# A change to a kernel

A Trainium2 kernel in raw Bass. Each change is traced through the code before it is run; then its result is given, and at the end why.

## The inputs

From the reference program:

~~~python
kernel_name = 'mk_vit_tower_d1_tok_img768_r4_3629e8'
~~~

The reference program's inputs, by name, type and shape:

~~~text
x: float32 [8, 3, 128, 128]
L0_tok_W: float32 [192, 768]
L0_tok_b: float32 [192]
L0_attn_Wq: float32 [192, 192]
L0_attn_bq: float32 [192]
L0_attn_Wk: float32 [192, 192]
L0_attn_bk: float32 [192]
L0_attn_Wv: float32 [192, 192]
L0_attn_bv: float32 [192]
L0_attn_Wo: float32 [192, 192]
L0_attn_bo: float32 [192]
L0_ffn_gate_w: float32 [32, 192]
L0_ffn_W1: float32 [32, 192, 512]
L0_ffn_b1: float32 [32, 512]
L0_ffn_W2: float32 [32, 512, 512]
L0_ffn_b2: float32 [32, 512]
L0_ffn_W3: float32 [32, 512, 64]
L0_ffn_b3: float32 [32, 64]
L0_ffn_Wl: float32 [32, 64, 192]
L0_ffn_bl: float32 [32, 192]
~~~

## The kernel

This version passes the check below. Parts that the changes do not touch are left out, as marked.

~~~python
from contextlib import ExitStack
import concourse.bass as bass
from concourse import mybir
F32 = mybir.dt.float32
BF16 = mybir.dt.bfloat16
I32 = mybir.dt.int32
U32 = mybir.dt.uint32
ALU = mybir.AluOpType
ACT = mybir.ActivationFunctionType
AX = mybir.AxisListType
P = 128
TOKENS, D = 512, 192
TILES = TOKENS // P
SEQ = 64
FEAT = 768
KT = FEAT // P
HEADS, HD = 12, 16
D0, D1 = 128, 64
H0, H1 = D0 // HD, D1 // HD
HP = HEADS // 2
VC = 2 * (HD + 1)
E, HID, BOT = 32, 512, 64
HT = HID // P
UNITS = E // 2
CAP = 64
EXTRA = 2 * TOKENS // CAP
NOWHERE = float(1 << 20)
RING = 4
W1C, W2C, W3C = 3 * HID, 2 * HT * HID, 2 * HT * BOT
LO, HI = W1C, W2C + W3C + D
WC = LO + HI
EPS = 1e-5
LAG = 3.0
(AT_LN1, AT_XNT, AT_QKV, AT_BIAS, AT_ROPE, AT_QKT, AT_SCORES, AT_SOFT, AT_PT, AT_VALUES, AT_ATT,
 AT_PROJECT, AT_LN2, AT_X2T, AT_GATE, AT_CHOOSE, AT_RANK, AT_SLOT) = (
    2.5, 5, 6, 8.5, 9.5, 12, 15, 16.5, 19, 21, 23, 26, 28, 30, 32, 33, 35, 36)
C_ID, C_TRI, C_CAUS, C_COS, C_SIN, C_M0, C_M1, C_IOTA, C_PAIR = range(9)
C_COLS = [P, P, SEQ, 2 * HD, 2 * HD, H0, H1, E, UNITS]
C_AT = [sum(C_COLS[:i]) for i in range(len(C_COLS) + 1)]
NC_ = C_AT[-1]
def vit_layer(nc, xp_d, wt_d, wqk_d, wv_d, wo_d, gate_d, rows_d, bv_d, consts_d, experts_d,
              b12_d, b3_d, bl_d, out_d):
    slots_d = nc.dram_tensor("slots_d", ((UNITS + EXTRA) * P, D), F32, kind="Internal").ap()
    results_d = nc.dram_tensor("results_d", ((UNITS + EXTRA) * P, D), F32, kind="Internal").ap()
    ctx = ExitStack()
    with ctx:
        def sb(name, shape, dt=F32):
            return ctx.enter_context(nc.sbuf_tensor(name, shape, dt))
        def sem(name):
            return ctx.enter_context(nc.semaphore(name))
        ring = sb("ring", [P, RING, WC])
        cst = sb("cst", [P, NC_])
        def const(i):
            return cst[:, C_AT[i]:C_AT[i + 1]]
        ident = const(C_ID)
        xp = sb("xp", [P, TILES, KT * P])
        wt = sb("wt", [P, KT, D])
# ... lines 58 to 64 left out
        b3 = sb("b3", [P, UNITS])
        bl = sb("bl", [E, D])
        identb = sb("identb", [P, P], BF16)
        causb = sb("causb", [P, H0, SEQ], BF16)
        trib = sb("trib", [P, P], BF16)
        onesb = sb("onesb", [P, P], BF16)
        halfneg = sb("halfneg", [P, 1])
        h = sb("h", [P, TILES, D])
        stats = sb("stats", [P, TILES, 6])
        mv = sb("mv", [P, TILES, 2])
        rstd = sb("rstd", [P, TILES])
        xn = sb("xn", [P, 2, D])
        xnT = sb("xnT", [P, 2, 2, P])
        qkb = sb("qkb", [P, 2, 2 * D])
        rcos = sb("rcos", [P, 2, 2 * D])
        rsin = sb("rsin", [P, 2 * D])
        rot = sb("rot", [P, 2, 2 * D])
        qT = sb("qT", [P, 2, 2, P])
        kx0 = sb("kx0", [P, 2, 2, H0 * SEQ])
        kx1 = sb("kx1", [P, 2, 2, H1 * SEQ])
        vbd = sb("vbd", [P, TILES, 2, HP * VC])
        smax = sb("smax", [P, 2, HEADS])
        ssub = sb("ssub", [P, HEADS * SEQ])
        prob = sb("prob", [P, 2, HEADS * SEQ])
        pT = sb("pT", [P, 2, HP * P])
        rden = sb("rden", [P, 2, HEADS])
        att = sb("att", [P, 2, D])
        attT = sb("attT", [P, 2, 2, P])
        h2 = sb("h2", [P, TILES, D])
        xn2 = sb("xn2", [P, TILES, D])
        xn2T = sb("xn2T", [P, 2, 2, P])
        lg = sb("lg", [P, TILES, E])
        s4 = sb("s4", [P, 8, TILES])
        top = sb("top", [P, TILES, 8])
        topi = sb("topi", [P, TILES, 8], U32)
        topf = sb("topf", [P, TILES, 2])
        oh = sb("oh", [P, TILES, 2, E])
        ohb = sb("ohb", [P, TILES, E], BF16)
        rtmp = kx0[:].rearrange("p a i n -> p (a i n)")
        ohr = rtmp[:, 0:TILES * 2 * E].rearrange("p (t k e) -> p t k e", t=TILES, k=2)
        gs, ge, prb, wd = (rtmp[:, i * P:(i + 1) * P].rearrange("p (t e) -> p t e", e=E) for i in range(2, 6))
        rank2 = sb("rank2", [P, TILES, 2])
        slot2 = sb("slot2", [P, 5, TILES, 2])
# ... lines 108 to 110 left out
        sl = sb("sl", [P, TILES, 2], I32)
        w12 = sb("w12", [P, 2, TILES])
        cnti = sb("cnti", [P, E], I32)
        xtra = sb("xtra", [P, 6, UNITS])
        bext = sb("bext", [P, E])
        xcount = sb("xcount", [1, EXTRA])
        xlist = sb("xlist", [1, EXTRA + 1], I32)
        y0 = prob[:, 0, :].rearrange("p (t d) -> p t d", t=TILES)
        wdT = prob[0:E, 1, 0:TILES * P].rearrange("p (t n) -> p t n", t=TILES)
        xtab = prob[0:1, 1, TILES * P:TILES * P + EXTRA * UNITS].rearrange("p (j u) -> p j u", j=EXTRA)
        blank = sb("blank", [P, D])
        xs = kx1[:].rearrange("p a i n -> p (a i n)")[:, 0:RING * D].rearrange("p (s c) -> p s c", s=RING)
        after_wt = wt[:].rearrange("p k d -> p (k d)")
        xm = after_wt[:, 0:2 * P].rearrange("p (b s) -> p b s", b=2)
        ob = after_wt[:, 2 * P:2 * P + RING * D].rearrange("p (b d) -> p b d", b=RING)
        picked = rtmp[:, 0:2 * TILES * D].rearrange("p (t k d) -> p t k d", t=TILES, k=2)
        xt = sb("xt", [P, 2, P])
        pre1, pre2, hb1, hb2, h1T_, h2T_ = (
            xp[:].rearrange("p t k -> p (t k)")[:, i * HID:(i + 1) * HID] for i in range(6))
        h1T, h2T = (v.rearrange("p (k s) -> p k s", k=HT) for v in (h1T_, h2T_))
        zbd = sb("zbd", [P, P])
        held = sb("held", [1, 1])
        bank = [ctx.enter_context(nc.psum_tensor(f"bank{i}", [P, 512], F32)) for i in range(8)]
        s_xp = [sem(f"s_xp{t}") for t in range(TILES)]
        s_wt, s_cst, s_rows, s_wqkv, s_late = map(sem, ("s_wt", "s_cst", "s_rows", "s_wqkv", "s_late"))
        s_lo = [sem(f"s_lo{i}") for i in range(RING)]
        s_hi = [sem(f"s_hi{i}") for i in range(RING)]
        s_set = sem("s_set")
        s_cast = sem("s_cast")
        s_v = sem("s_v")
        s_blank, s_scat, s_spill, s_out = map(sem, ("s_blank", "s_scat", "s_spill", "s_out"))
        s_xs = [sem(f"s_xs{i}") for i in range(RING)]
        (embedded, h_done, st1, rs1, xn_done, xnt_ps, xnt_done, qk_ps, v_ps, qkb_done, cos_done, v_done,
         rot_done, qt_ps, kt_ps, qt_done, kx1_done, kx0_done, sc_ps, sub_done, exp_done, pt_ps, pt_done,
         pv_ps, att_done, at_ps, at_done, wo_ps, hbo_done, st2, rs2, xn2_done, x2_ps, x2_done,
         lg_ps, lg_done, out_done) = (sem(n) for n in (
             "embedded h_done st1 rs1 xn_done xnt_ps xnt_done qk_ps v_ps qkb_done cos_done v_done "
             "rot_done qt_ps kt_ps qt_done kx1_done kx0_done sc_ps sub_done exp_done pt_ps pt_done "
             "pv_ps att_done at_ps at_done wo_ps hbo_done st2 rs2 xn2_done x2_ps x2_done "
             "lg_ps lg_done out_done").split())
        gsub, gexp, oh_done, rank_ps, rank_read, first_done, slot_done, xlist_done, wd_done, wdt_ps, wdt_done, bl_ps, y0_done = (
            sem(n) for n in ("gsub gexp oh_done rank_ps rank_read first_done slot_done xlist_done wd_done wdt_ps wdt_done "
                             "bl_ps y0_done").split())
        (x_ps, x_done, l1_ps, c1_done, ta_ps, a1_done, g1_done, l2_ps, c2_done, tb_ps, a2_done, g2_done,
# ... lines 155 to 161 left out
        def in_order(stages):
            return [(fn, t) for _, t, fn in sorted(((t * LAG + at, t, fn) for fn, at in stages for t in range(TILES)),
                                                   key=lambda x: x[:2])]
        @block.sync
        def _(sp):
            def load_lo(pair, s):
                sp.dma_start(ring[:, s, 0:LO], experts_d[pair, :, 0:LO]).then_inc(s_lo[s], 16)
            def load_hi(pair, s):
                sp.dma_start(ring[:, s, LO:WC], experts_d[pair, :, LO:WC]).then_inc(s_hi[s], 16)
            def load_rows(unit_, s):
                sp.dma_start(xs[:, s, :], by_unit[:, bass.ds(unit_, 1), :].rearrange("p u c -> p (u c)"))\
                    .then_inc(s_xs[s], 16)
# ... lines 174 to 191 left out
            for u in range(RING):
                load_lo(u, u)
                load_hi(u, u)
                if u == 1:
                    sp.wait_ge(s_set, 10)
                    zeros = blank[:].unsqueeze(1).to_broadcast([P, UNITS, D])
                    sp.dma_start(by_unit[:, 0:UNITS, :], zeros).then_inc(s_blank, 16)
# ... lines 199 to 204 left out
            def store(unit_, s):
                sp.dma_start(results_d.rearrange("(u p) c -> p u c", p=P)[:, bass.ds(unit_, 1), :]
                             .rearrange("p u c -> p (u c)"), ob[:, s, :]).then_inc(s_ob[s], 16)
# ... lines 208 to 226 left out
            for s in range(1, RING):
                sp.wait_ge(o_done, UNITS - RING + 1 + s)
                store(UNITS - RING + s, s)
            with sp.If(extra > 1):
                with sp.Fori(1, extra) as j:
                    pair = sp.value_load(xlist[0:1, bass.ds(j, 1)], min_val=0, max_val=UNITS - 1)
                    sp.wait_ge(o_done, j + UNITS)
# ... lines 234 to 236 left out
                    load_hi(pair, 0)
            with sp.If(extra > 0):
                sp.wait_ge(o_done, extra + UNITS)
                store(extra + (UNITS - 1), 0)
            for t in range(TILES):
                sp.wait_ge(out_done, t + 1)
                sp.dma_start(out_d.rearrange("(t p) d -> p t d", p=P)[:, t, :], y0[:, t, :]).then_inc(s_out, 16)
            sp.wait_ge(s_out, 16 * TILES)
        @block.gpsimd
        def _(pool):
            finished = []
            def done(ins, signal):
                ins.then_inc(signal, 1)
                finished.append(signal)
                pool.wait_ge(signal, finished.count(signal))
            done(pool.memset(vbd[:], 0.0), s_set)
            vr = vbd[:].rearrange("p t i (c v) -> p (t i c) v", v=VC)
            done(pool.memset(vr[0:64, :, HD:HD + 1], 1.0), s_set)
            done(pool.memset(vr[64:P, :, VC - 1:VC], 1.0), s_set)
            done(pool.memset(halfneg[:], -0.5), s_set)
            done(pool.memset(qT[D1:P, :, 1, :], 0.0), s_set)
            done(pool.memset(kx1[D1:P], 0.0), s_set)
            done(pool.memset(blank[:], 0.0), s_set)
            done(pool.memset(onesb[:], 1.0), s_set)
            done(pool.memset(xt[:], 0.0), s_set)
            done(pool.memset(zbd[:], 0.0), s_set)
            for s in range(RING):
                done(pool.memset(held[:], 0.0), s_ob[s])
            def inverse_root(t, stat, ready):
                pool.wait_ge(stat, t + 1)
                done(pool.tensor_scalar(rstd[:, t:t + 1], mv[:, t, 1:2], EPS, None, ALU.add), s_pool)
                done(pool.tensor_tensor(rstd[:, t:t + 1], rstd[:, t:t + 1], halfneg[:], ALU.pow), ready)
            def ln1(t):
                inverse_root(t, st1, rs1)
            def rope_cos(t):
                pool.wait_ge(qkb_done, t + 1)
                if t >= 2:
                    pool.wait_ge(rot_done, t - 1)
                done(pool.tensor_tensor(rcos[:, t % 2, :].rearrange("p (a n d) -> p a n d", a=2, d=HD),
                                   qkb[:, t % 2, :].rearrange("p (a n d) -> p a n d", a=2, d=HD),
                                   const(C_COS).rearrange("p (a d) -> p a d", a=2).unsqueeze(2)
                                   .to_broadcast([P, 2, HEADS, HD]), ALU.mult), cos_done)
            def hbo_add(t):
                pool.wait_ge(xn_done, t + 1)
                done(pool.tensor_tensor(h[:, t, :], h[:, t, :], rows[:, 3 * D:4 * D], ALU.add), hbo_done)
            def ln2(t):
                inverse_root(t, st2, rs2)
            def dispatch(t):
                pool.wait_ge(first_done, t + 1)
                pool.wait_ge(xn2_done, t + 1)
                if t == 0:
                    pool.wait_ge(s_blank, 48)
                for k in range(2):
                    pool.indirect_dma_start(slots_d, bass.IndirectOffsetOnAxis(ap=first_sl[:, t, k:k + 1], axis=0),
                                            xn2[:, t, :], None, bounds_check=UNITS * P - 1, oob_is_err=False)\
                        .then_inc(s_scat, 16)
            pool.wait_ge(s_rows, 16)
# ... lines 294 to 297 left out
            pool.wait_ge(xlist_done, 1)
            extra = pool.value_load(xlist[0:1, EXTRA:EXTRA + 1], min_val=0, max_val=EXTRA)
            with pool.If(extra > 0):
                for t in range(TILES):
                    for k in range(2):
                        pool.indirect_dma_start(slots_d, bass.IndirectOffsetOnAxis(ap=spill_sl[:, t, k:k + 1], axis=0),
                                                xn2[:, t, :], None, bounds_check=(UNITS + EXTRA) * P - 1,
                                                oob_is_err=False).then_inc(s_spill, 16)
            for s in range(1, RING):
                pool.wait_ge(s_ob[s], 1 + 16 * (UNITS // RING))
            pool.wait_ge(s_ob[0], extra * 16 + (1 + 16 * (UNITS // RING)))
            pool.tensor_tensor(held[:], halfneg[0:1, :], halfneg[0:1, :], ALU.add).then_inc(s_pool, 1)
            pool.wait_ge(y0_done, 1)
            for t in range(TILES):
                for k in range(2):
                    pool.indirect_dma_start(picked[:, t, k, :], None, results_d,
                                            bass.IndirectOffsetOnAxis(ap=sl[:, t, k:k + 1], axis=0))\
                        .then_inc(s_pick[t], 16)
        @block.scalar
        def _(act):
            act.wait_ge(s_cst, 16)
            act.activation(identb[:], ident, ACT.Copy)
            act.activation(trib[:], const(C_TRI), ACT.Copy)
            act.activation(causb[:], const(C_CAUS).unsqueeze(1).to_broadcast([P, H0, SEQ]),
                           ACT.Copy).then_inc(s_cast, 1)
            act.wait_ge(s_set, 10)
            def copies(dst, src_bank, t, ready, done):
                act.wait_ge(ready, t + 1)
                act.activation(dst[:, t % 2, 0, :], src_bank[:, 0:P], ACT.Copy)
                act.activation(dst[0:D1, t % 2, 1, :], src_bank[0:D1, P:2 * P], ACT.Copy).then_inc(done, 1)
            def xn_t(t):
                if t >= 2:
                    act.wait_ge(v_ps, t - 1)
                copies(xnT, bank[2], t, xnt_ps, xnt_done)
            def q_t(t):
                if t >= 2:
                    act.wait_ge(sc_ps, t - 1)
                copies(qT, bank[6], t, qt_ps, qt_done)
                for n in range(H1):
                    last = act.activation(
                        kx1[0:D1, t % 2].rearrange("p i (n s) -> p i n s", s=SEQ)[:, :, n, :],
                        bank[6][0:D1, 2 * P:3 * P].rearrange("p (i s) -> p i s", s=SEQ),
                        ACT.Copy, scale=const(C_M1)[0:D1, n:n + 1])
                last.then_inc(kx1_done, 1)
            def exp_s(t):
                if t >= 2:
                    act.wait_ge(pt_ps, t - 1)
                act.wait_ge(sub_done, t + 1)
                act.activation(prob[:, t % 2, :], ssub[:], ACT.Exp).then_inc(exp_done, 1)
            def p_t(t):
                if t >= 2:
                    act.wait_ge(pv_ps, t - 1)
                act.wait_ge(pt_ps, t + 1)
                act.activation(pT[:, t % 2, 0:4 * P], bank[2][:], ACT.Copy)
                act.activation(pT[:, t % 2, 4 * P:6 * P], bank[3][:, 0:2 * P], ACT.Copy).then_inc(pt_done, 1)
            def att_t(t):
                if t >= 2:
                    act.wait_ge(wo_ps, t - 1)
                copies(attT, bank[6], t, at_ps, at_done)
            def xn2_t(t):
                if t >= 2:
                    act.wait_ge(lg_ps, t - 1)
                copies(xn2T, bank[2], t, x2_ps, x2_done)
            for stage, t in in_order([(xn_t, AT_XNT), (q_t, AT_QKT), (exp_s, AT_SOFT), (p_t, AT_PT),
                                      (att_t, AT_ATT), (xn2_t, AT_X2T)]):
                stage(t)
            act.wait_ge(gsub, 1)
            act.activation(ge, gs, ACT.Exp).then_inc(gexp, 1)
            def copy_1(u):
                act.wait_ge(l1_ps, u + 1)
                act.activation(pre1[:], bank[1][:], ACT.Copy).then_inc(c1_done, 1)
            def copy_2(u):
                act.wait_ge(l2_ps, u + 1)
                act.activation(pre2[:], bank[2][:], ACT.Copy).then_inc(c2_done, 1)
            def gelu_1(u):
                act.wait_ge(a1_done, u + 1)
                act.activation(h1T_, hb1[:], ACT.Gelu).then_inc(g1_done, 1)
            def gelu_2(u):
                act.wait_ge(a2_done, u + 1)
                act.activation(h2T_, hb2[:], ACT.Gelu).then_inc(g2_done, 1)
            def unit(u, more):
                copy_2(u)
                if more:
                    copy_1(u + 1)
                gelu_2(u)
                if more:
                    gelu_1(u + 1)
            copy_1(0)
            gelu_1(0)
            with act.Fori(0, UNITS - 1) as u:
                unit(u, True)
            unit(UNITS - 1, False)
            act.wait_ge(xlist_done, 1)
            extra = act.value_load(xlist[0:1, EXTRA:EXTRA + 1], min_val=0, max_val=EXTRA)
            with act.If(extra > 0):
                with act.Fori(0, extra) as j:
                    copy_1(j + UNITS)
                    gelu_1(j + UNITS)
                    copy_2(j + UNITS)
                    gelu_2(j + UNITS)
        @block.vector
        def _(dve):
            chain = [0]
            def link(ins):
                chain[0] += 1
                ins.then_inc(s_v, 1)
                dve.wait_ge(s_v, chain[0])
            def ln1_a(t):
                dve.wait_ge(embedded, t + 1)
                ins = dve.tensor_tensor(h[:, t, :], bank[t % 2][:, 0:D], rows[:, 0:D], ALU.add)
                ins.then_inc(h_done, 1)
                dve.wait_ge(h_done, t + 1)
                link(dve.bn_stats(stats[:, t, :], h[:, t, :]))
                dve.bn_aggr(mv[:, t, :], stats[:, t, :]).then_inc(st1, 1)
            def ln1_b(t):
                dve.wait_ge(rs1, t + 1)
                if t >= 2:
                    dve.wait_ge(xnt_ps, t - 1)
                dve.wait_ge(st1, t + 1)
                dve.tensor_scalar(xn[:, t % 2, :], h[:, t, :], mv[:, t, 0:1], rstd[:, t:t + 1],
                                  ALU.subtract, ALU.mult).then_inc(xn_done, 1)
            def qkv(t):
                dve.wait_ge(qk_ps, t + 1)
# ... lines 421 to 434 left out
            def rope(t):
# ... lines 436 to 447 left out
                if t >= 2:
                    dve.wait_ge(kt_ps, t - 1)
                dve.tensor_tensor(rot[:, t % 2, :], rcos[:, t % 2, :], rsin[:], ALU.add).then_inc(rot_done, 1)
            def keys(t):
                dve.wait_ge(kt_ps, t + 1)
                if t >= 2:
                    dve.wait_ge(sc_ps, t - 1)
                for i in range(2):
                    last = dve.tensor_tensor(
                        kx0[:, t % 2, i, :].rearrange("p (n s) -> p n s", s=SEQ),
                        bank[7][:, i * SEQ:(i + 1) * SEQ].unsqueeze(1).to_broadcast([P, H0, SEQ]),
                        const(C_M0).unsqueeze(2).to_broadcast([P, H0, SEQ]), ALU.mult)
                last.then_inc(kx0_done, 1)
            def scores(t):
# ... lines 462 to 471 left out
                dve.tensor_tensor(out[:, H0:HEADS, :], s1, m[:, H0:HEADS].unsqueeze(2).to_broadcast([P, H1, SEQ]),
                                  ALU.subtract).then_inc(sub_done, 1)
            def attend(t):
                dve.wait_ge(pv_ps, t + 1)
                pv = bank[4][:, 0:HP * VC].rearrange("p (n v) -> p n v", v=HD + 1)
                if t >= 2:
                    dve.wait_ge(at_ps, t - 1)
                link(dve.reciprocal(rden[:, t % 2, :], pv[:, :, HD]))
                dve.tensor_tensor(att[:, t % 2, :].rearrange("p (n d) -> p n d", d=HD), pv[:, :, 0:HD],
                                  rden[:, t % 2, :].unsqueeze(2).to_broadcast([P, HEADS, HD]), ALU.mult)\
                    .then_inc(att_done, 1)
            def ln2_a(t):
                dve.wait_ge(wo_ps, t + 1)
                dve.wait_ge(hbo_done, t + 1)
                link(dve.tensor_tensor(h2[:, t, :], bank[0][:, 0:D], h[:, t, :], ALU.add))
                link(dve.bn_stats(stats[:, t, :], h2[:, t, :]))
                dve.bn_aggr(mv[:, t, :], stats[:, t, :]).then_inc(st2, 1)
            def ln2_b(t):
                dve.wait_ge(rs2, t + 1)
                dve.wait_ge(st2, t + 1)
                dve.tensor_scalar(xn2[:, t, :], h2[:, t, :], mv[:, t, 0:1], rstd[:, t:t + 1],
                                  ALU.subtract, ALU.mult).then_inc(xn2_done, 1)
            iota = const(C_IOTA)
            def choose(t):
                dve.wait_ge(lg_ps, t + 1)
                dve.tensor_copy(lg[:, t, :], bank[5][:, 0:E]).then_inc(lg_done, 1)
                dve.wait_ge(lg_done, t + 1)
                link(dve.max(top[:, t, :], lg[:, t, :]))
                link(dve.max_index(topi[:, t, :], top[:, t, :], lg[:, t, :]))
                link(dve.tensor_copy(topf[:, t, :], topi[:, t, 0:2]))
                link(dve.tensor_tensor(oh[:, t], iota.unsqueeze(1).to_broadcast([P, 2, E]),
                                       topf[:, t, :].unsqueeze(2).to_broadcast([P, 2, E]), ALU.is_equal))
                dve.tensor_tensor(ohb[:, t, :], oh[:, t, 0, :], oh[:, t, 1, :], ALU.add).then_inc(oh_done, 1)
            def place(t):
                dve.wait_ge(rank_ps, t + 1)
                if t == 0:
                    dve.wait_ge(sc_ps, TILES)
                dve.tensor_tensor(ohr[:, t], bank[7][:, 0:E].unsqueeze(1).to_broadcast([P, 2, E]),
                                  oh[:, t], ALU.mult).then_inc(rank_read, 1)
                dve.wait_ge(rank_read, t + 1)
                link(dve.tensor_reduce(rank2[:, t, :], ohr[:, t], AX.X, ALU.add))
                dve.tensor_scalar(slot2[:, 0, t, :], rank2[:, t, :], float(CAP), NOWHERE, ALU.is_ge, ALU.mult)
# ... lines 514 to 518 left out
            dve.wait_ge(s_cst, 16)
            dve.wait_ge(s_set, 10)
            dve.wait_ge(s_wqkv, 96)
            for stage, t in in_order([(ln1_a, AT_LN1), (ln1_b, AT_XNT - 0.5), (qkv, AT_BIAS), (rope, AT_ROPE),
# ... lines 523 to 538 left out
            incl_ = src
            link(dve.tensor_tensor(xtab, incl_[0:1, :].unsqueeze(1).to_broadcast([1, EXTRA, UNITS]),
                                   iota[0:1, 0:EXTRA].unsqueeze(2).to_broadcast([1, EXTRA, UNITS]), ALU.is_le))
            link(dve.tensor_reduce(xcount[:], xtab, AX.X, ALU.add))
            link(dve.tensor_scalar(xcount[:], xcount[:], float(UNITS - 1), None, ALU.min))
            dve.tensor_copy(xlist[:, 0:EXTRA], xcount[:])
            link(dve.tensor_copy(xlist[:, EXTRA:EXTRA + 1], incl_[0:1, UNITS - 1:UNITS]))
            base = xtra[:, 4, :]
            dve.memset(base[:, 0:1], 0.0)
            link(dve.tensor_copy(base[:, 1:UNITS], incl_[:, 0:UNITS - 1]))
            link(dve.tensor_tensor(base, base, const(C_PAIR), ALU.subtract))
            for e in range(2):
                last = dve.tensor_scalar(bext[:].rearrange("p (u e) -> p u e", e=2)[:, :, e], base,
                                         float(UNITS - 1), float(P), ALU.add, ALU.mult)
            link(last)
            beyond, plain, jump, round_, away = (slot2[:, i] for i in range(5))
            dve.tensor_copy(rounds[:], rank2[:])
            link(dve.tensor_tensor(ohr, bext[:].unsqueeze(1).unsqueeze(1).to_broadcast(both), oh[:], ALU.mult))
            dve.tensor_scalar(rounds[:], rounds[:], 6, 6, ALU.logical_shift_right, ALU.logical_shift_left)
            dve.tensor_scalar(beyond, rank2[:], float(CAP), None, ALU.is_ge)
            link(dve.tensor_reduce(jump, ohr, AX.X, ALU.add))
            link(dve.tensor_tensor(round_, rounds[:], jump, ALU.add))
            dve.tensor_scalar(away, beyond, -NOWHERE, NOWHERE, ALU.mult, ALU.add)
            link(dve.tensor_tensor(round_, round_, beyond, ALU.mult))
            link(dve.tensor_tensor(plain, plain, round_, ALU.add))
            dve.tensor_copy(sl[:], plain)
            dve.tensor_tensor(spill_sl[:], plain, away, ALU.add).then_inc(xlist_done, 1)
            m, z, rz, den = (s4[:, i, :] for i in range(4))
            m = top[:, :, 0]
            dve.tensor_tensor(gs, lg[:], m.unsqueeze(2).to_broadcast(wide), ALU.subtract).then_inc(gsub, 1)
            dve.wait_ge(gexp, 1)
            link(dve.tensor_reduce(z, ge, AX.X, ALU.add))
            link(dve.reciprocal(rz, z))
            link(dve.tensor_tensor(prb, ge, rz.unsqueeze(2).to_broadcast(wide), ALU.mult))
            link(dve.tensor_tensor(ohr, prb.unsqueeze(2).to_broadcast(both), oh[:], ALU.mult))
            for k in range(2):
                last = dve.tensor_reduce(w12[:, k, :], ohr[:, :, k, :], AX.X, ALU.add)
            link(last)
            link(dve.tensor_tensor(den, w12[:, 0, :], w12[:, 1, :], ALU.add))
            link(dve.tensor_scalar(den, den, 1e-20, None, ALU.add))
            link(dve.reciprocal(rz, den))
            link(dve.tensor_tensor(w12[:], w12[:], rz.unsqueeze(1).to_broadcast([P, 2, TILES]), ALU.mult))
            for k in range(2):
                last = dve.tensor_tensor(ohr[:, :, k, :], oh[:, :, k, :], w12[:, k, :].unsqueeze(2)
                                         .to_broadcast(wide), ALU.mult)
            link(last)
            dve.tensor_tensor(wd, ohr[:, :, 0, :], ohr[:, :, 1, :], ALU.add).then_inc(wd_done, 1)
            dve.wait_ge(wdt_ps, 1)
            dve.tensor_copy(prob[0:E, 1, 0:TILES * P], bank[6][0:E, :]).then_inc(wdt_done, 1)
            dve.wait_ge(bl_ps, 1)
            for t in range(TILES):
                last = dve.tensor_tensor(y0[:, t, :], bank[t // 2 + 2][:, (t % 2) * D:(t % 2 + 1) * D],
                                         h2[:, t, :], ALU.add)
            last.then_inc(y0_done, 1)
            def rows_in(u, b):
                dve.wait_ge(x_ps, u + 1)
                dve.tensor_copy(xm[:, b, :], bank[0][:, 64:64 + P])
                dve.tensor_copy(xt[0:64, b, 0:64], bank[0][0:64, 0:64])
                dve.tensor_copy(xt[64:P, b, 64:P], bank[0][64:P, P + 64:2 * P]).then_inc(x_done, 1)
            def add_bias(u, pair, k, out, bank_, ready, done):
                dve.wait_ge(ready, u + 1)
                dve.tensor_tensor(out[:].rearrange("p (k s) -> p k s", s=CAP),
                                  bank_[:].rearrange("p (k s) -> p k s", s=CAP),
                                  pair_bias(pair, k).to_broadcast([P, 2 * HT, CAP]), ALU.add).then_inc(done, 1)
            def pair_bias(pair, k):
                return b12[:, bass.ds(pair, 1), k, :].rearrange("p u k -> p (u k)").unsqueeze(2)
            def bottle(u, pair):
                dve.wait_ge(l3_ps, u + 1)
                for half in range(2):
                    q = slice(64 * half, 64 * half + 64)
                    last = dve.tensor_scalar(zbd[q, q], bank[5][q, 0:CAP], b3[q, bass.ds(pair, 1)], None, ALU.add)
                last.then_inc(z_done, 1)
            def results(u, s, sent):
                dve.wait_ge(o_ps, u + 1)
                dve.wait_ge(s_ob[s], sent)
                dve.tensor_copy(ob[:, s, :], bank[6][:, 0:D]).then_inc(o_done, 1)
            def unit(g, s, more, more2):
                u = g * RING + s
                add_bias(u, u, 1, hb2, bank[4], tb_ps, a2_done)
                if more:
                    add_bias(u + 1, u + 1, 0, hb1, bank[3], ta_ps, a1_done)
                bottle(u, u)
                if more2:
                    rows_in(u + 2, s % 2)
                results(u, s, g * 16 + 1)
            dve.wait_ge(s_late, 16 * 7)
            rows_in(0, 0)
            rows_in(1, 1)
            add_bias(0, 0, 0, hb1, bank[3], ta_ps, a1_done)
            with dve.Fori(0, UNITS // RING - 1) as g:
                for s in range(RING):
                    unit(g, s, True, True)
            for s in range(RING):
                unit(UNITS // RING - 1, s, s + 1 < RING, s + 2 < RING)
            dve.wait_ge(xlist_done, 1)
            extra = dve.value_load(xlist[0:1, EXTRA:EXTRA + 1], min_val=0, max_val=EXTRA)
            with dve.If(extra > 0):
                with dve.Fori(0, extra) as j:
                    pair = dve.value_load(xlist[0:1, bass.ds(j, 1)], min_val=0, max_val=UNITS - 1)
                    u = j + UNITS
                    rows_in(u, 0)
                    add_bias(u, pair, 0, hb1, bank[3], ta_ps, a1_done)
                    add_bias(u, pair, 1, hb2, bank[4], tb_ps, a2_done)
                    bottle(u, pair)
                    results(u, 0, j * 16 + (1 + 16 * (UNITS // RING)))
            for t in range(TILES):
                dve.wait_ge(s_pick[t], 16 * 2)
                for k in range(2):
                    last = dve.scalar_tensor_tensor(y0[:, t, :], picked[:, t, k, :], w12[:, k, t:t + 1], y0[:, t, :],
                                                    ALU.mult, ALU.add)
                    last.then_inc(out_done, 1) if k else link(last)
        @block.tensor
        def _(pe):
            mm, tr = nc.tensor.matmul, nc.tensor.transpose
            def channels_t(src, out_bank):
                tr(out_bank[:, 0:P], src[:, 0:D0], ident)
                return tr(out_bank[0:D1, P:2 * P], src[:, D0:D], ident)
            def embed(t):
                pe.wait_ge(s_xp[t], 16)
                if t >= 2:
                    pe.wait_ge(h_done, t - 1)
                for k in range(KT):
                    last = mm(bank[t % 2][:, 0:D], xp[:, t, k * P:(k + 1) * P], wt[:, k, :],
                              start=k == 0, stop=k == KT - 1)
                last.then_inc(embedded, 1)
            def xn_t(t):
                pe.wait_ge(xn_done, t + 1)
                if t >= 1:
                    pe.wait_ge(xnt_done, t)
                channels_t(xn[:, t % 2, :], bank[2]).then_inc(xnt_ps, 1)
# ... lines 669 to 683 left out
            def qk_t(t):
                pe.wait_ge(rot_done, t + 1)
                if t >= 1:
                    pe.wait_ge(kx1_done, t)
                    pe.wait_ge(kx0_done, t)
                r = rot[:, t % 2, :]
                channels_t(r[:, 0:D], bank[6])
                tr(bank[6][0:D1, 2 * P:3 * P], r[:, D + D0:2 * D], ident).then_inc(qt_ps, 1)
                tr(bank[7][:, 0:P], r[:, D:D + D0], ident).then_inc(kt_ps, 1)
            def scores(t):
                if t == 0:
# ... lines 695 to 713 left out
            def p_t(t):
                pe.wait_ge(xnt_done, TILES) if t == 0 else pe.wait_ge(pt_done, t)
                pe.wait_ge(exp_done, t + 1)
                for c in range(HP):
                    last = tr(bank[2 + c // 4][:, (c % 4) * P:(c % 4 + 1) * P],
                              prob[:, t % 2, c * P:(c + 1) * P], ident)
                last.then_inc(pt_ps, 1)
# ... lines 721 to 734 left out
            def att_t(t):
                pe.wait_ge(kx1_done, TILES) if t == 0 else pe.wait_ge(at_done, t)
                pe.wait_ge(att_done, t + 1)
                channels_t(att[:, t % 2, :], bank[6]).then_inc(at_ps, 1)
            def project(t):
                if t == 0:
                    pe.wait_ge(sub_done, TILES)
                    pe.wait_ge(s_late, 16 * 7)
                else:
                    pe.wait_ge(st2, t)
                pe.wait_ge(at_done, t + 1)
                mm(bank[0][:, 0:D], attT[:, t % 2, 0, :], wo0[:], start=True, stop=False)
                mm(bank[0][:, 0:D], attT[0:D1, t % 2, 1, :], wo1[:], start=False, stop=True).then_inc(wo_ps, 1)
            def xn2_t(t):
                pe.wait_ge(pt_done, TILES) if t == 0 else pe.wait_ge(x2_done, t)
                pe.wait_ge(xn2_done, t + 1)
                channels_t(xn2[:, t, :], bank[2]).then_inc(x2_ps, 1)
            def gate(t):
                pe.wait_ge(v_done, TILES) if t == 0 else pe.wait_ge(lg_done, t)
                pe.wait_ge(x2_done, t + 1)
                o = bank[5][:, 0:E]
                mm(o, xn2T[:, t % 2, 0, :], g0[:], start=True, stop=False)
                mm(o, xn2T[0:D1, t % 2, 1, :], g1[:], start=False, stop=True).then_inc(lg_ps, 1)
            def rank(t):
                pe.wait_ge(kx0_done, TILES) if t == 0 else pe.wait_ge(rank_read, t)
                pe.wait_ge(oh_done, t + 1)
                o = bank[7][:, 0:E]
                for t2 in range(t + 1):
                    last = mm(o, trib[:] if t2 == t else onesb[:], ohb[:, t2, :], start=t2 == 0, stop=t2 == t)
                last.then_inc(rank_ps, 1)
            pe.wait_ge(s_wt, 16)
            pe.wait_ge(s_cst, 16)
            pe.wait_ge(s_wqkv, 96)
            for stage, t in in_order([(embed, 0), (xn_t, AT_XNT), (qkv, AT_QKV), (qk_t, AT_QKT), (scores, AT_SCORES),
                                      (p_t, AT_PT), (values, AT_VALUES), (att_t, AT_ATT), (project, AT_PROJECT),
                                      (xn2_t, AT_X2T), (gate, AT_GATE), (rank, AT_RANK)]):
                stage(t)
            pe.wait_ge(att_done, TILES)
            for t in range(TILES):
                last = mm(bank[4][:, 0:E], onesb[:], ohb[:, t, :], start=t == 0,
                          stop=t == TILES - 1)
            last.then_inc(rank_ps, 1)
            pe.wait_ge(wd_done, 1)
            pe.wait_ge(at_done, TILES)
            for t in range(TILES):
                last = tr(bank[6][0:E, t * P:(t + 1) * P], wd[:, t, :], ident)
            last.then_inc(wdt_ps, 1)
            pe.wait_ge(wdt_done, 1)
            for t in range(TILES):
                last = mm(bank[t // 2 + 2][:, (t % 2) * D:(t % 2 + 1) * D], wdT[:, t, :], bl[:],
                          start=True, stop=True)
            last.then_inc(bl_ps, 1)
            def rows_t(u, s, arrived):
                pe.wait_ge(s_xs[s], arrived)
                pe.wait_ge(x_done, u)
                tr(bank[0][:, 0:P], xs[:, s, 0:D0], ident)
                tr(bank[0][:, P:2 * P], xs[:, s, D1:D], ident).then_inc(x_ps, 1)
            def w1(s, c):
                return ring[:, s, c * HID:(c + 1) * HID]
            def layer_1(u, s, b, arrived):
                pe.wait_ge(x_done, u + 1)
                pe.wait_ge(s_lo[s], arrived)
                mm(bank[1][0:64, :], xm[:, b, 64:P], w1(s, 0), start=True, stop=False, skip_group_check=True)
                mm(bank[1][64:P, :], xm[:, b, 0:64], w1(s, 1), start=True, stop=False, skip_group_check=True)
                mm(bank[1][:], xt[:, b, :], w1(s, 2), start=False, stop=True, skip_group_check=True)\
                    .then_inc(l1_ps, 1)
            def hidden_t(u, pre, out_bank, ready, done):
                pe.wait_ge(ready, u + 1)
                for k in range(HT):
                    last = tr(out_bank[:, k * P:(k + 1) * P], pre[:, k * P:(k + 1) * P], ident)
                last.then_inc(done, 1)
            def layer_2(u, s, arrived):
                pe.wait_ge(s_hi[s], arrived)
                pe.wait_ge(g1_done, u + 1)
                for k in range(HT):
                    for half in range(2):
                        q = slice(64 * half, 64 * half + 64)
                        c = LO + (half * HT + k) * HID
                        last = mm(bank[2][q, :], h1T[:, k, q], ring[:, s, c:c + HID], start=k == 0,
                                  stop=k == HT - 1)
                last.then_inc(l2_ps, 1)
            def layer_3(u, s):
                pe.wait_ge(g2_done, u + 1)
                for half in range(2):
                    q = slice(64 * half, 64 * half + 64)
                    for k in range(HT):
                        c = LO + W2C + (half * HT + k) * BOT
                        last = mm(bank[5][q, 0:CAP], ring[:, s, c:c + BOT], h2T[:, k, q], start=k == 0,
                                  stop=k == HT - 1)
                last.then_inc(l3_ps, 1)
            def layer_4(u, s):
                pe.wait_ge(z_done, u + 1)
                mm(bank[6][:, 0:D], zbd[:], ring[:, s, WC - D:WC], start=True, stop=True).then_inc(o_ps, 1)
            def unit(g, s, more, more2):
                u = g * RING + s
                def arrival(ahead):
                    return (g + (s + ahead) // RING) * 16 + 16
                layer_2(u, s, arrival(0))
                if more:
                    nxt = (s + 1) % RING
                    layer_1(u + 1, nxt, nxt % 2, arrival(1))
                hidden_t(u, pre2, bank[4], c2_done, tb_ps)
                if more:
                    hidden_t(u + 1, pre1, bank[3], c1_done, ta_ps)
                layer_3(u, s)
                if more2:
                    rows_t(u + 2, (s + 2) % RING, arrival(2))
                layer_4(u, s)
            pe.wait_ge(y0_done, 1)
            rows_t(0, 0, 16)
            rows_t(1, 1, 16)
            layer_1(0, 0, 0, 16)
            hidden_t(0, pre1, bank[3], c1_done, ta_ps)
            with pe.Fori(0, UNITS // RING - 1) as g:
                for s in range(RING):
                    unit(g, s, True, True)
            for s in range(RING):
                unit(UNITS // RING - 1, s, s + 1 < RING, s + 2 < RING)
            pe.wait_ge(xlist_done, 1)
            extra = pe.value_load(xlist[0:1, EXTRA:EXTRA + 1], min_val=0, max_val=EXTRA)
            with pe.If(extra > 0):
                with pe.Fori(0, extra) as j:
                    u = j + UNITS
                    arrived = j * 16 + (UNITS // RING + 1) * 16
                    rows_t(u, 0, arrived)
                    layer_1(u, 0, 0, arrived)
                    hidden_t(u, pre1, bank[3], c1_done, ta_ps)
                    layer_2(u, 0, arrived)
                    hidden_t(u, pre2, bank[4], c2_done, tb_ps)
                    layer_3(u, 0)
                    layer_4(u, 0)
def kernel(**inputs):
    import numpy as np
    import concourse.bacc as bacc
    from concourse.bass_utils import run_bass_kernel_spmd
    a = {k: np.asarray(v) for k, v in inputs.items()}
    x = a["x"].reshape(TILES, 2, 3, 8, 16, 8, 16).transpose(0, 4, 6, 2, 1, 3, 5)
    x = x.reshape(TILES, KT, P, P).transpose(0, 2, 1, 3).reshape(TILES, P, KT * P)
    wt = a["L0_tok_W"].T.reshape(KT, P, D).transpose(1, 0, 2)
    wqk = np.concatenate([a["L0_attn_Wq"].T, a["L0_attn_Wk"].T], 1)
    wv = a["L0_attn_Wv"].T.reshape(D, HP, 2, HD).transpose(0, 2, 1, 3).reshape(D, D)
    bv = a["L0_attn_bv"].reshape(HP, 2, HD).transpose(1, 0, 2).reshape(2, HP * HD)
    rows = np.concatenate([a["L0_tok_b"], a["L0_attn_bq"], a["L0_attn_bk"], a["L0_attn_bo"]])
    w1 = a["L0_ffn_W1"].reshape(UNITS, 2, D, HID)
    tails = np.concatenate([w1[:, 0, 0:D1], w1[:, 1, D0:D]], 1)
    w2 = a["L0_ffn_W2"].reshape(UNITS, 2, HT, P, HID).transpose(0, 3, 1, 2, 4).reshape(UNITS, P, W2C)
    w3 = a["L0_ffn_W3"].reshape(UNITS, 2, HT, P, BOT).transpose(0, 3, 1, 2, 4).reshape(UNITS, P, W3C)
    wl = a["L0_ffn_Wl"].reshape(UNITS, 2 * BOT, D)
    experts = np.concatenate([w1[:, 0, D1:D], w1[:, 1, 0:D0], tails, w2, w3, wl], 2)
    def by_hidden(b):
        return b.reshape(UNITS, 2, HT, P).transpose(3, 0, 2, 1).reshape(P, UNITS, HT * 2)
    b12 = np.stack([by_hidden(a["L0_ffn_b1"]), by_hidden(a["L0_ffn_b2"])], 2)
    b3 = a["L0_ffn_b3"].reshape(UNITS, 2 * BOT).T
    c = np.zeros((P, NC_), np.float32)
    def put(i, v):
        c[:, C_AT[i]:C_AT[i + 1]] = v
    p = np.arange(P)
    put(C_ID, p[:, None] == p[None, :])
    put(C_TRI, p[:, None] < p[None, :])
    put(C_CAUS, np.where(np.arange(SEQ)[None, :] > (p % SEQ)[:, None], -1e30, 0.0))
    inv = (1.0 / 10000.0 ** (np.arange(0, HD, 2, dtype=np.float32) / np.float32(HD))).astype(np.float32)
    ang = (p % SEQ).astype(np.float32)[:, None] * inv[None, :]
    cos, sin = np.cos(ang), np.sin(ang)
    scale = 1.0 / np.sqrt(np.float32(HD))
    cos2, sin2 = np.concatenate([cos, cos], 1), np.concatenate([-sin, sin], 1)
    put(C_COS, np.concatenate([cos2 * scale, cos2], 1))
    put(C_SIN, np.concatenate([sin2 * scale, sin2], 1))
    put(C_M0, (p // HD)[:, None] == np.arange(H0)[None, :])
    put(C_M1, (p // HD)[:, None] == np.arange(H1)[None, :])
    put(C_IOTA, np.arange(E)[None, :])
    put(C_PAIR, np.arange(UNITS)[None, :])
    arrays = {"xp": x, "wt": wt, "wqk": wqk, "wv": wv, "wo": a["L0_attn_Wo"].T, "gate": a["L0_ffn_gate_w"].T,
              "rows": rows, "bv": bv, "consts": c, "experts": experts, "b12": b12, "b3": b3,
              "bl": a["L0_ffn_bl"]}
    arrays = {f"in_{k}": np.ascontiguousarray(v) for k, v in arrays.items()}
    nc = bacc.Bacc("TRN2", target_bir_lowering=False, num_devices=1)
    args = [nc.dram_tensor(k, v.shape, F32, kind="ExternalInput").ap() for k, v in arrays.items()]
    out = nc.dram_tensor("out", (TOKENS, D), F32, kind="ExternalOutput").ap()
    vit_layer(nc, *args, out)
    r = run_bass_kernel_spmd(nc, [arrays], core_ids=[0])
    return r.results[0]["out"].reshape(TILES * 2, SEQ, D)
~~~

## The check

Each version is built for the chip and then run in the instruction-level simulator with its race detector on. The run must end, and the outputs must be finite and agree with the reference within bounds. A version can fail by a data race, a semaphore race, a deadlock, NaN or inf, wrong values, a read of memory that it has not written, or a refusal by the build. The simulator fills memory that was never written with NaN and refuses most reads of bytes that still belong to an earlier tile.

## Change 1, to the kernel above

~~~diff
--- before.py
+++ after.py
@@ -30,6 +30,7 @@
 LO, HI = W1C, W2C + W3C + D
 WC = LO + HI
 EPS = 1e-5
+WARM_1, WARM_2 = 22, 12
 LAG = 3.0
 (AT_LN1, AT_XNT, AT_QKV, AT_BIAS, AT_ROPE, AT_QKT, AT_SCORES, AT_SOFT, AT_PT, AT_VALUES, AT_ATT,
  AT_PROJECT, AT_LN2, AT_X2T, AT_GATE, AT_CHOOSE, AT_RANK, AT_SLOT) = (
@@ -75,8 +76,8 @@
         rstd = sb("rstd", [P, TILES])
         xn = sb("xn", [P, 2, D])
         xnT = sb("xnT", [P, 2, 2, P])
-        qkb = sb("qkb", [P, 2, 2 * D])
-        rcos = sb("rcos", [P, 2, 2 * D])
+        qk_area = sb("qk_area", [P, 4, 2 * D])
+        qkb, rcos = qk_area[:, 0:2], qk_area[:, 2:4]
         rsin = sb("rsin", [P, 2 * D])
         rot = sb("rot", [P, 2, 2 * D])
         qT = sb("qT", [P, 2, 2, P])
@@ -123,7 +124,7 @@
         after_wt = wt[:].rearrange("p k d -> p (k d)")
         xm = after_wt[:, 0:2 * P].rearrange("p (b s) -> p b s", b=2)
         ob = after_wt[:, 2 * P:2 * P + RING * D].rearrange("p (b d) -> p b d", b=RING)
-        picked = rtmp[:, 0:2 * TILES * D].rearrange("p (t k d) -> p t k d", t=TILES, k=2)
+        picked = qk_area[:].rearrange("p t (k d) -> p t k d", k=2)
         xt = sb("xt", [P, 2, P])
         pre1, pre2, hb1, hb2, h1T_, h2T_ = (
             xp[:].rearrange("p t k -> p (t k)")[:, i * HID:(i + 1) * HID] for i in range(6))
@@ -249,6 +250,7 @@
                 ins.then_inc(signal, 1)
                 finished.append(signal)
                 pool.wait_ge(signal, finished.count(signal))
+            done(pool.memset(blank[:], 0.0), s_set)
             done(pool.memset(vbd[:], 0.0), s_set)
             vr = vbd[:].rearrange("p t i (c v) -> p (t i c) v", v=VC)
             done(pool.memset(vr[0:64, :, HD:HD + 1], 1.0), s_set)
@@ -256,7 +258,6 @@
             done(pool.memset(halfneg[:], -0.5), s_set)
             done(pool.memset(qT[D1:P, :, 1, :], 0.0), s_set)
             done(pool.memset(kx1[D1:P], 0.0), s_set)
-            done(pool.memset(blank[:], 0.0), s_set)
             done(pool.memset(onesb[:], 1.0), s_set)
             done(pool.memset(xt[:], 0.0), s_set)
             done(pool.memset(zbd[:], 0.0), s_set)
@@ -307,7 +308,6 @@
                 pool.wait_ge(s_ob[s], 1 + 16 * (UNITS // RING))
             pool.wait_ge(s_ob[0], extra * 16 + (1 + 16 * (UNITS // RING)))
             pool.tensor_tensor(held[:], halfneg[0:1, :], halfneg[0:1, :], ALU.add).then_inc(s_pool, 1)
-            pool.wait_ge(y0_done, 1)
             for t in range(TILES):
                 for k in range(2):
                     pool.indirect_dma_start(picked[:, t, k, :], None, results_d,
@@ -563,33 +563,6 @@
             link(dve.tensor_tensor(plain, plain, round_, ALU.add))
             dve.tensor_copy(sl[:], plain)
             dve.tensor_tensor(spill_sl[:], plain, away, ALU.add).then_inc(xlist_done, 1)
-            m, z, rz, den = (s4[:, i, :] for i in range(4))
-            m = top[:, :, 0]
-            dve.tensor_tensor(gs, lg[:], m.unsqueeze(2).to_broadcast(wide), ALU.subtract).then_inc(gsub, 1)
-            dve.wait_ge(gexp, 1)
-            link(dve.tensor_reduce(z, ge, AX.X, ALU.add))
-            link(dve.reciprocal(rz, z))
-            link(dve.tensor_tensor(prb, ge, rz.unsqueeze(2).to_broadcast(wide), ALU.mult))
-            link(dve.tensor_tensor(ohr, prb.unsqueeze(2).to_broadcast(both), oh[:], ALU.mult))
-            for k in range(2):
-                last = dve.tensor_reduce(w12[:, k, :], ohr[:, :, k, :], AX.X, ALU.add)
-            link(last)
-            link(dve.tensor_tensor(den, w12[:, 0, :], w12[:, 1, :], ALU.add))
-            link(dve.tensor_scalar(den, den, 1e-20, None, ALU.add))
-            link(dve.reciprocal(rz, den))
-            link(dve.tensor_tensor(w12[:], w12[:], rz.unsqueeze(1).to_broadcast([P, 2, TILES]), ALU.mult))
-            for k in range(2):
-                last = dve.tensor_tensor(ohr[:, :, k, :], oh[:, :, k, :], w12[:, k, :].unsqueeze(2)
-                                         .to_broadcast(wide), ALU.mult)
-            link(last)
-            dve.tensor_tensor(wd, ohr[:, :, 0, :], ohr[:, :, 1, :], ALU.add).then_inc(wd_done, 1)
-            dve.wait_ge(wdt_ps, 1)
-            dve.tensor_copy(prob[0:E, 1, 0:TILES * P], bank[6][0:E, :]).then_inc(wdt_done, 1)
-            dve.wait_ge(bl_ps, 1)
-            for t in range(TILES):
-                last = dve.tensor_tensor(y0[:, t, :], bank[t // 2 + 2][:, (t % 2) * D:(t % 2 + 1) * D],
-                                         h2[:, t, :], ALU.add)
-            last.then_inc(y0_done, 1)
             def rows_in(u, b):
                 dve.wait_ge(x_ps, u + 1)
                 dve.tensor_copy(xm[:, b, :], bank[0][:, 64:64 + P])
@@ -625,6 +598,26 @@
             rows_in(0, 0)
             rows_in(1, 1)
             add_bias(0, 0, 0, hb1, bank[3], ta_ps, a1_done)
+            m, z, rz, den = (s4[:, i, :] for i in range(4))
+            m = top[:, :, 0]
+            dve.tensor_tensor(gs, lg[:], m.unsqueeze(2).to_broadcast(wide), ALU.subtract).then_inc(gsub, 1)
+            dve.wait_ge(gexp, 1)
+            link(dve.tensor_reduce(z, ge, AX.X, ALU.add))
+            link(dve.reciprocal(rz, z))
+            link(dve.tensor_tensor(prb, ge, rz.unsqueeze(2).to_broadcast(wide), ALU.mult))
+            link(dve.tensor_tensor(ohr, prb.unsqueeze(2).to_broadcast(both), oh[:], ALU.mult))
+            for k in range(2):
+                last = dve.tensor_reduce(w12[:, k, :], ohr[:, :, k, :], AX.X, ALU.add)
+            link(last)
+            link(dve.tensor_tensor(den, w12[:, 0, :], w12[:, 1, :], ALU.add))
+            link(dve.tensor_scalar(den, den, 1e-20, None, ALU.add))
+            link(dve.reciprocal(rz, den))
+            link(dve.tensor_tensor(w12[:], w12[:], rz.unsqueeze(1).to_broadcast([P, 2, TILES]), ALU.mult))
+            for k in range(2):
+                last = dve.tensor_tensor(ohr[:, :, k, :], oh[:, :, k, :], w12[:, k, :].unsqueeze(2)
+                                         .to_broadcast(wide), ALU.mult)
+            link(last)
+            dve.tensor_tensor(wd, ohr[:, :, 0, :], ohr[:, :, 1, :], ALU.add).then_inc(wd_done, 1)
             with dve.Fori(0, UNITS // RING - 1) as g:
                 for s in range(RING):
                     unit(g, s, True, True)
@@ -641,6 +634,12 @@
                     add_bias(u, pair, 1, hb2, bank[4], tb_ps, a2_done)
                     bottle(u, pair)
                     results(u, 0, j * 16 + (1 + 16 * (UNITS // RING)))
+            dve.wait_ge(wdt_ps, 1)
+            dve.tensor_copy(prob[0:E, 1, 0:TILES * P], bank[7][0:E, :]).then_inc(wdt_done, 1)
+            for t in range(TILES):
+                dve.wait_ge(bl_ps, t + 1)
+                dve.tensor_tensor(y0[:, t, :], bank[t][:, 0:D], h2[:, t, :], ALU.add).then_inc(y0_done, 1)
+            dve.wait_ge(y0_done, TILES)
             for t in range(TILES):
                 dve.wait_ge(s_pick[t], 16 * 2)
                 for k in range(2):
@@ -762,6 +761,11 @@
                 for t2 in range(t + 1):
                     last = mm(o, trib[:] if t2 == t else onesb[:], ohb[:, t2, :], start=t2 == 0, stop=t2 == t)
                 last.then_inc(rank_ps, 1)
+            def keep_warm(products):
+                for _ in range(products):
+                    mm(bank[7][:, 0:D], blank[:, 0:P], blank[:], start=True, stop=True)
+            pe.wait_ge(s_set, 1)
+            keep_warm(WARM_1)
             pe.wait_ge(s_wt, 16)
             pe.wait_ge(s_cst, 16)
             pe.wait_ge(s_wqkv, 96)
@@ -774,16 +778,6 @@
                 last = mm(bank[4][:, 0:E], onesb[:], ohb[:, t, :], start=t == 0,
                           stop=t == TILES - 1)
             last.then_inc(rank_ps, 1)
-            pe.wait_ge(wd_done, 1)
-            pe.wait_ge(at_done, TILES)
-            for t in range(TILES):
-                last = tr(bank[6][0:E, t * P:(t + 1) * P], wd[:, t, :], ident)
-            last.then_inc(wdt_ps, 1)
-            pe.wait_ge(wdt_done, 1)
-            for t in range(TILES):
-                last = mm(bank[t // 2 + 2][:, (t % 2) * D:(t % 2 + 1) * D], wdT[:, t, :], bl[:],
-                          start=True, stop=True)
-            last.then_inc(bl_ps, 1)
             def rows_t(u, s, arrived):
                 pe.wait_ge(s_xs[s], arrived)
                 pe.wait_ge(x_done, u)
@@ -840,7 +834,8 @@
                 if more2:
                     rows_t(u + 2, (s + 2) % RING, arrival(2))
                 layer_4(u, s)
-            pe.wait_ge(y0_done, 1)
+            pe.wait_ge(rank_read, TILES)
+            keep_warm(WARM_2)
             rows_t(0, 0, 16)
             rows_t(1, 1, 16)
             layer_1(0, 0, 0, 16)
@@ -863,6 +858,14 @@
                     hidden_t(u, pre2, bank[4], c2_done, tb_ps)
                     layer_3(u, 0)
                     layer_4(u, 0)
+            pe.wait_ge(wd_done, 1)
+            for t in range(TILES):
+                last = tr(bank[7][0:E, t * P:(t + 1) * P], wd[:, t, :], ident)
+            last.then_inc(wdt_ps, 1)
+            pe.wait_ge(wdt_done, 1)
+            pe.wait_ge(a1_done, extra + UNITS)
+            for t in range(TILES):
+                mm(bank[t][:, 0:D], wdT[:, t, :], bl[:], start=True, stop=True).then_inc(bl_ps, 1)
 def kernel(**inputs):
     import numpy as np
     import concourse.bacc as bacc
~~~

### Trace

1. Hunks in order.
 - New constants `WARM_1, WARM_2 = 22, 12`.
 - `qkb` and `rcos` become halves of one `qk_area` [P, 4, 2*D].
 - `picked` moves from `rtmp` (kx0) to `qk_area`.
 - The `blank` memset moves from seventh to first among the `s_set` increments.
 - The pool engine loses `wait_ge(y0_done, 1)` before the gathers.
 - DVE: the block from `gs` to `y0_done` leaves its place after `xlist_done`. Its gate part (`gsub`, `gexp`, `wd_done`) goes after `add_bias(0, ...)`, ahead of the unit loop.
 - DVE: the `wdt_ps`/`bl_ps`/`y0` part goes after the extra units, reading banks 7 and 0 to 3, with `y0_done` now one per tile.
 - PE: `keep_warm` writes bank 7, first after `s_set` 1, then after `rank_read` TILES.
 - PE: the `wd` transposes and `bl` products move to the end. The wait for `y0_done` before `rows_t(0, ...)` becomes `rank_read`.
 - No hunk touches the scalar block.

2. `qk_area`: 4 x 384 floats equals the former 2 x 384 plus 2 x 384, so SBUF does not grow. `picked` is `"p t (k d) -> p t k d"` with k=2, giving [P, 4, 2, 192], and the gather destination `picked[:, t, k, :]` is 192 floats, a row of `results_d`. `qkb[:, t % 2, :]` and `rcos[:, t % 2, :]` index 0 or 1 of a two-row view. The shapes agree.

3. Can the gathers overwrite `qk_area` while rope still reads it? The pool waits `s_ob[s]` at 1 + 16*4 = 65 first. All but the first of those increments come from stores that sp issues after `o_done`, which DVE raises in `results`, long after its tile stages. The pool's own `rope_cos` reads are closed by `done`. `sl` is written before `spill_sl`, whose instruction raises `xlist_done`, and DVE is a strict FIFO by the Trainium skill's tensor engine page; `results` runs many linked instructions later still. The removed `y0_done` wait guarded the `rtmp` alias, which is gone.

4. `s_set`: blank, vbd, two ones columns, halfneg, qT, kx1, onesb, xt, zbd are ten, so `wait_ge(s_set, 10)` keeps its count. Each `done` waits for its own increment before the next, so value 1 can only mean `blank` has landed. `keep_warm` then reads written zeros: stationary [128, 128], moving [128, 192], output 192 fp32 columns, under the 512 of one bank.

5. Bank 7 and the warm products. The first batch precedes every other use on the PE queue, and the matmuls complete in program order. Before the second batch, `rank_read` 4 covers the four DVE reads `bank[7][:, 0:E]` in `place`. The keys reads of bank 7 are covered by `pe.wait_ge(kx0_done, TILES)` in `rank(0)`. Nothing else printed reads bank 7 until the end.

6. `rows_t(0, ...)` writes bank 0 after `rank_read` 4 instead of `y0_done`. The last earlier reader of bank 0 is `ln2_a(3)`. The PE `project` products precede it, and DVE runs in `in_order`, where the ln2 position 28 comes before the slot position 36 for the same tile. `place(3)` raising `rank_read` therefore follows that read. That closes.

7. Now the moved gate part, against the ACT engine. The scalar block, unchanged, runs after its tile stages: `act.wait_ge(gsub, 1)`, then `act.activation(ge, gs, ACT.Exp).then_inc(gexp, 1)`, and only then `copy_1(0)` and `gelu_1(0)`. Who raises `gsub`? Only the DVE line `dve.tensor_tensor(gs, lg[:], ...).then_inc(gsub, 1)`. In the old text it followed `xlist_done` at once. In the new text DVE must first pass `rows_in(0, 0)`, `rows_in(1, 1)` and `add_bias(0, 0, 0, hb1, bank[3], ta_ps, a1_done)`.

8. What does that `add_bias` wait for? Its first line is `dve.wait_ge(ready, u + 1)`, here `ta_ps` >= 1. `ta_ps` is raised in `hidden_t(0, pre1, bank[3], c1_done, ta_ps)` on PE. That call starts with `pe.wait_ge(ready, u + 1)`, here `c1_done` >= 1. `c1_done` is raised by `act.activation(pre1[:], bank[1][:], ACT.Copy).then_inc(c1_done, 1)` in `copy_1`, and the first call, `copy_1(0)`, sits below `act.wait_ge(gsub, 1)`.

9. Run by hand at u = 0. `x_ps` reaches 1 and 2 from `rows_t(0)` and `rows_t(1)`; the second needs `x_done` 1 from DVE, which `rows_in(0, 0)` gives. `x_done` becomes 2. `layer_1(0)` waits `x_done` 1 and `s_lo[0]` 16, then raises `l1_ps` to 1. PE stands at `c1_done` >= 1 with value 0. DVE stands at `ta_ps` >= 1 with value 0. ACT stands at `gsub` >= 1 with value 0. Each needs the next: ACT needs DVE, DVE needs PE, PE needs ACT.

10. Could another increment break the ring? `c1_done` appears elsewhere only as the wait in `hidden_t` and in the declaration. `ta_ps` is raised nowhere but by the `hidden_t(..., ta_ps)` calls, which all wait on `c1_done`. `gsub` has the one DVE line. The engines take their own streams in order, so ACT does not reach `copy_1(0)` past its wait. The omitted stretches do not hold the engine parts in question: the ACT block is printed whole, and the DVE and PE lines from here on are printed too. The ring holds on every schedule and for any inputs.

11. Remaining places, briefly. The final `tr` into `bank[7][0:E, ...]` and the copy to `prob[0:E, 1, 0:512]` use columns separate from `xtab` at 512 to 768. The `bl` products write banks 0 to 3. DVE reaching `wdt_done` closes its bank 0 reads, `a1_done` at extra + 16 closes bank 3, and PE's own earlier waits on `c1_done` and `c2_done` close banks 1 and 2. `dve.wait_ge(bl_ps, t + 1)` matches four increments. `y0_done` is waited at TILES = 4. `wd` in columns 640 to 768 of `rtmp` is no longer overlaid by `picked`. None of this is reached.

12. The stretch before the stall shows no race, no unwritten read and no illegal operand in the printed lines, so nothing certain comes ahead of the ring. The forecast is a hang shortly after the first two row transposes: ACT at `gsub`, DVE at `ta_ps`, PE at `c1_done`, with sp and the pool engine then stuck behind results that never come.

Verdict before the run: it deadlocks (chance of passing: 2 in 100).

### Result

The version deadlocked.

~~~text
DeadlockException: Deadlock detected!
simulate(): machine quiescent with 29 timeline(s) still parked — deadlock:
  core 0 I-1022: parked on SemWait { wait: SyncWait { sync_type: semaphore, id: 182, ant_name: Some("ta_ps"), wait_mode: sem_ge_imm, wait_value: Some(1), wait_reg: None }, receive_overhead_ns: 7 }
  core 0 I-1761: parked on SemWait { wait: SyncWait { sync_type: semaphore, id: 181, ant_name: Some("c1_done"), wait_mode: sem_ge_imm, wait_value: Some(1), wait_reg: None }, receive_overhead_ns: 29 }
[cut]
~~~

## Trying a fix

Steps 7 to 10 found this: DVE's `ta_ps` >= 1 is I-1022 and PE's `c1_done` >= 1 is I-1761; ACT's `gsub` entry would be in the cut part. The repair lets ACT run `copy_1(0)` and `gelu_1(0)` before its exponential, matching DVE's new order; hoisting DVE's subtraction would undo part of the move.

~~~diff
--- before.py
+++ after.py
@@ -362,6 +362,4 @@
                                       (att_t, AT_ATT), (xn2_t, AT_X2T)]):
                 stage(t)
-            act.wait_ge(gsub, 1)
-            act.activation(ge, gs, ACT.Exp).then_inc(gexp, 1)
             def copy_1(u):
                 act.wait_ge(l1_ps, u + 1)
@@ -385,4 +383,6 @@
             copy_1(0)
             gelu_1(0)
+            act.wait_ge(gsub, 1)
+            act.activation(ge, gs, ACT.Exp).then_inc(gexp, 1)
             with act.Fori(0, UNITS - 1) as u:
                 unit(u, True)
~~~

`copy_1(0)` raises `c1_done`, PE raises `ta_ps`, and DVE raises `a1_done` and then `gsub`, so ACT passes `gelu_1(0)` and its exponential; `gexp` then frees DVE before either unit loop. No count or space total changes. `gs` and `ge` overlap neither the unit buffers nor `picked`. The remaining risk is a fault that the stall hid: an alias of `kx0`, `prob` or `qk_area` in a left-out line, or the new tail on banks 0 to 3 and 7. Chance of passing: 88 in 100.

The patched version passed the check.

The run confirms that the ring is gone and that the rest of the change passes with it; the patched version was not run on a chip. The patch cures the fault and keeps every part of the change. The exponential now stands behind `gelu_1(0)`, which gives up nothing of the move: change 1 had already put the line that raises `gsub` behind `add_bias(0, ...)`, which needs `copy_1(0)`. Raising `gsub` on DVE above `rows_in(0, 0)` would be another place to mend.

## Why change 1 failed

The rule comes from the code: each engine runs its own stream in order, so a wait whose incrementer stands, through other engines, behind that same wait is never met. In the first kernel the DVE line raising `gsub` stood before `rows_in(0, 0)`, which protected the same ACT lines. A chip would hang too (not run); the Trainium skill's hang page lists an unsatisfiable set of semaphore waits as a cause.

The trace in hindsight. Steps 7 to 9 decided it, and step 10 rightly found no other incrementer. Recounted: ten `s_set` increments, 1 + 16*4 = 65, `wd` at columns 640 to 768, `xtab` at 512 to 768. Step 6 rests partly on the omitted DVE stage list for where `ln2_a` stands, and step 3 on omitted sp lines for the stores. The deadlock settles nothing about the gathers into `qk_area` or the late `bl` products; the patched version keeps them and passes, which supports steps 2 to 6 and 11 in the simulator only. The trace named no second fault, and the run showed none.

To carry over. When a block that raises a semaphore is moved later on one engine, follow every wait it now stands behind through the other engines' streams, and check that none needs an increment that stands behind the wait for that semaphore; one that stands before that wait, as `copy_1(0)` does in the patched version, is safe.
